# A change to a kernel

A Trainium2 kernel in raw Bass. Each change is traced through the code before it is run; then its result is given, and at the end why.

## The inputs

From the reference program:

~~~python
kernel_name = 'mk_gps_d2_gnn_r8_2fac3e'
~~~

The reference program's inputs, by name, type and shape:

~~~text
x: float32 [6250, 256]
src: int32 [106250]
dst: int32 [106250]
L0_gnn_W_left: float32 [512, 256]
L0_gnn_b_left: float32 [256]
L0_gnn_W_right: float32 [256, 256]
L0_mix_w_qkv: float32 [1536, 256]
L0_mix_w_out: float32 [256, 512]
L0_mix_b_out: float32 [256]
L0_ffn_Wr: float32 [256, 8]
L0_ffn_br: float32 [8]
L0_ffn_W1: float32 [8, 256, 256]
L0_ffn_b1: float32 [8, 256]
L0_ffn_g1: float32 [8, 256]
L0_ffn_be1: float32 [8, 256]
L0_ffn_m1: float32 [8, 256]
L0_ffn_v1: float32 [8, 256]
L0_ffn_W2: float32 [8, 256, 256]
L0_ffn_b2: float32 [8, 256]
L0_ffn_g2: float32 [8, 256]
L0_ffn_be2: float32 [8, 256]
L0_ffn_m2: float32 [8, 256]
L0_ffn_v2: float32 [8, 256]
L0_ffn_Wo: float32 [8, 256, 256]
L0_ffn_bo: float32 [8, 256]
L1_gnn_W: float32 [256, 256]
L1_gnn_b: float32 [256]
L1_gnn_mag_w: float32 [1, 256]
L1_gnn_mag_b: float32 [1]
L1_gnn_attn_w: float32 [1, 512]
L1_mix_W_qkv: float32 [256, 384]
L1_mix_W_out: float32 [128, 256]
L1_mix_b_out: float32 [256]
L1_ffn_router_w: float32 [8, 256]
L1_ffn_w1: float32 [8, 256, 256]
L1_ffn_b1: float32 [8, 256]
L1_ffn_w2: float32 [8, 256, 256]
L1_ffn_b2: float32 [8, 256]
~~~

## The kernel

This version passes the check below. Parts that the changes do not touch are left out, as marked.

~~~python
from contextlib import ExitStack
import concourse.bass as bass
from concourse import mybir
F32 = mybir.dt.float32
F16 = mybir.dt.float16
I32 = mybir.dt.int32
ALU = mybir.AluOpType
ACT = mybir.ActivationFunctionType
AX = mybir.AxisListType.X
P = 128
N = 6250
E = 106250
D = 256
KD = D // P
T = 125
NT = N // T
PAIRS = NT // 2
TP = 2 * T
CH = 18
WIN = CH * P
# ... lines 21 to 26 left out
HD0 = 64
# ... lines 28 to 32 left out
LN_EPS = 1e-5
# ... lines 34 to 36 left out
def col(ap, n):
    return ap.unsqueeze(2).to_broadcast([ap.shape[0], ap.shape[1], n])
def mid(ap, n):
    return ap.unsqueeze(1).to_broadcast([ap.shape[0], n, ap.shape[1]])
ROOT_STEPS = 11
def inverse_root(dve, step, y, x, t):
    step(dve.tensor_scalar(t.bitcast(I32), x.bitcast(I32), 1, None, ALU.logical_shift_right))
    step(dve.tensor_scalar(y.bitcast(I32), t.bitcast(I32), -1.0, float(0x5F3759DF), ALU.mult, ALU.add))
    for _ in range(3):
        step(dve.tensor_tensor(t, y, y, ALU.mult))
        step(dve.scalar_tensor_tensor(t, t, -0.5, x, ALU.mult, ALU.mult))
        step(dve.scalar_tensor_tensor(y, t, 1.5, y, ALU.add, ALU.mult))
def gps_kernel(nc, a, out):
    ctx = ExitStack()
    with ctx:
        def sb(name, shape, dt=F32):
            return ctx.enter_context(nc.sbuf_tensor(name, shape, dt))
        def sem(name):
            return ctx.enter_context(nc.semaphore(name))
# ... lines 56 to 60 left out
        xtab = nc.dram_tensor("xtab", (N, 2 * D), F16).ap()
        xnT_d = nc.dram_tensor("xnT_d", (P, KD, N), F32).ap()
# ... lines 63 to 72 left out
        kT_all = sb("kT_all", [P, N])
        v_all = sb("v_all", [T, NT, HID1])
        ring = sb("ring", [P, 2, CH, ROW1])
# ... lines 76 to 79 left out
        srcw = sb("srcw", [P, NT * CH], I32)
        relw = sb("relw", [P, NT * CH])
        idx = sb("idx", [P, 2, CH], I32)
        ident = sb("ident", [P, P])
        ones = sb("ones", [P, P])
        ones16 = sb("ones16", [P, 1], F16)
        zeros = sb("zeros", [P, 512])
        iota = sb("iota", [P, T])
        thr = sb("thr", [P, NT])
# ... lines 89 to 108 left out
        flag = sb("flag", [1, 1], I32)
        ht_all = sb("ht_all", [T, NT])
        iota8 = sb("iota8", [T, EX])
        fl = sb("fl", [P, 4])
        lay = sb("lay", [P, 512])
        nothing = sb("nothing", [1, 96])
        xin = sb("xin", [T, 2, D])
        xT = sb("xT", [P, KD, TP])
        base = sb("base", [T, 2, D])
        st = sb("st", [T, 2, 6])
        mv = sb("mv", [T, 2, 2])
        rs = sb("rs", [T, 2])
        nb = sb("nb", [T, 2])
# ... lines 122 to 129 left out
        sm = sb("sm", [T, 24, 2])
# ... lines 131 to 133 left out
        ps = [ctx.enter_context(nc.psum_tensor(f"ps{i}", [P, 512], F32)) for i in range(8)]
# ... lines 135 to 139 left out
        wkvT = f2[:, 2048:2048 + 2 * KV0].rearrange("p (k d) -> p k d", k=KD)
# ... lines 141 to 145 left out
        load_experts0 = sem("load_experts0")
        load_experts1 = sem("load_experts1")
# ... lines 148 to 153 left out
        asum = kT_all[:, 648:649]
        bfull = kT_all[:, 656:656 + 2 * T].rearrange("p (t n) -> p t n", t=2)
        magb = kT_all[0:T, 910:911]
        wright = kT_all[:, 1024:1024 + 2 * D].rearrange("p (k d) -> p k d", k=KD)
        wmean = kT_all[:, 1600:1632]
        bnt = kT_all[:, 1664:1664 + 64].rearrange("p (l v n) -> p l v n", l=2, v=2)
        dst_all = v_all[:, :, :].rearrange("p t d -> p (t d)")[:, 0:850].bitcast(I32)
        dstf = v_all[:, :, :].rearrange("p t d -> p (t d)")[:, 900:985]
# ... lines 162 to 170 stand in the diff
        for k in range(KD):
            for g in range(2):
                turns.append((wkvT[:, k, 512 * g:512 * g + 512],
                              [(wqkv0[:, 4 + 4 * g + r, k * P:k * P + P], P) for r in range(4)]))
# ... lines 175 to 187 left out
        def carry(engine):
# ... lines 189 to 191 left out
            if engine.engine == nc.gpsimd.engine:
                return engine.tensor_tensor(target, nothing[0:1, 0:1], nothing[0:1, 1:2], ALU.add)
            return engine.memset(target, 0.0)
# ... lines 195 to 200 stand in the diff
        turned_copied = sem("turned_copied")
        s_dve = sem("setup_dve")
        s_count = sem("setup_counted")
# ... lines 204 to 206 left out
        s_match = sem("setup_matches")
        windows = sem("windows_loaded")
        nslow_zero = sem("nslow_zero")
        with nc.Block() as block:
            @block.sync
            def _(sp):
# ... lines 213 to 242 left out
                sp.dma_start(Wo[:, :, :, :], a["L0_ffn_Wo"].rearrange("e (k p) d -> p e k d", p=P)).then_inc(load_experts0, 16)
                sp.wait_ge(zeroed, 1)
                for k in range(PAIRS):
# ... lines 246 to 257 stand in the diff
                pool.memset(ident[:, :], 0.0).then_inc(made, 1)
                pool.memset(ones[:, :], 1.0).then_inc(made, 1)
                pool.memset(nothing[:, 0:2], 0.0).then_inc(made, 1)
                pool.memset(ones16[:, :], 1.0).then_inc(made, 1)
                pool.memset(hrow[:, :, D:D + 1], 1.0).then_inc(made, 1)
                pool.iota(idx[:, 0, 0:1], pattern=[[0, 1]], base=0, channel_multiplier=0).then_inc(made, 1)
                pool.iota(kT_all[:, 2000:2000 + T].bitcast(I32), pattern=[[1, T]], base=0, channel_multiplier=0).then_inc(made, 1)
                pool.iota(kT_all[:, 2200:2200 + NT].bitcast(I32), pattern=[[T, NT]], base=0, channel_multiplier=0).then_inc(made, 1)
                pool.wait_ge(made, 8)
# ... lines 267 to 269 left out
            def _(dve):
                n = [0]
                def step(ins):
                    n[0] += 1
                    ins.then_inc(s_dve, 1)
                    dve.wait_ge(s_dve, n[0])
# ... lines 276 to 311 left out
                step(dve.tensor_reduce(asum, asq, AX, ALU.add))
                dve.tensor_copy(bfull, col(bcol, T)).then_inc(s_count, 1)
# ... lines 314 to 316 left out
                step(dve.tensor_copy(c3[:, 0:1], magb))
                step(dve.tensor_copy(asum, ps[5][:, 16:17]))
                inverse_root(dve, step, hbound[:, :], asum, asq[:, 0:1])
# ... lines 320 to 338 stand in the diff
                pe.wait_ge(s_count, 1)
                pe.matmul(ps[4][0:1, 0:NT], ones[0:T, 0:1], cnt, start=True, stop=True).then_inc(s_norm, 1)
                pe.wait_ge(load_setup, 16 * setup_loads[0])
                for g, (target, sources) in enumerate(turns):
# ... lines 343 to 345 left out
                    for src, r in sources:
                        last = pe.transpose(ps[g % 4][:, at:at + r], src, ident[0:r, 0:r])
                        at += r
                    last.then_inc(turned, 1)
                pe.wait_ge(s_count, 2)
                for k in range(KD):
                    for o in range(2):
                        pe.matmul(ps[5][:, 2 * k:2 * k + 2], gnnW[:, o, k * P:k * P + P], acol[:, :, o],
                                  start=(o == 0), stop=(o == 1))
# ... lines 355 to 367 stand in the diff
        xTp = [xT[:, :, 0:T], xT[:, :, T:TP]]
        a_load = [sem("a_x_loaded_0"), sem("a_x_loaded_1")]
        a_norm = sem("a_stats_mean")
        a_root = sem("a_root_steps")
        a_nb = sem("a_shift")
        a_xn = sem("a_xn")
        a_hi = sem("a_hi")
        a_lo = sem("a_lo")
        a_tab = sem("a_table_stored")
        a_tr = sem("a_turned")
        a_xT = sem("a_xT")
        a_xTs = sem("a_xT_stored")
        a_kv = sem("a_kv")
        a_k = sem("a_k_copied")
        a_sq = sem("a_squares")
        a_ms = sem("a_mean_squares")
        a_r = sem("a_kv_var_product")
        a_v = sem("a_v_scaled")
        a_dots = sem("a_dots")
# ... lines 387 to 430 stand in the diff
                    for u in range(2):
                        t = i * 2 + u
                        pool.wait_ge(a_hi, t + 1)
                        pool.tensor_tensor(x16[:, u, D:2 * D], xn[:, u, :], x16[:, u, 0:D], ALU.subtract)\
# ... lines 435 to 517 stand in the diff
            def _(dve):
                dve.memset(dsb, 0.0).then_inc(f_copied, 1)
                dve.wait_ge(f_copied, 1)
                for h in range(2):
                    r = slice(HD0 * h, HD0 * h + HD0)
                    dve.tensor_scalar(dsb[r, :, r], ps[6][r, :].rearrange("p (q d) -> p q d", q=4)[:, :, r],
                                      1.0 / N, None, ALU.mult).then_inc(f_copied, 1)
                dve.wait_ge(f_product, 1)
                for g in range(2):
                    dve.tensor_copy(gsb[:, 2 * g:2 * g + 2, :].rearrange("p q d -> p (q d)"), ps[g][:, :])\
                        .then_inc(f_copied, 1)
# ... lines 529 to 534 stand in the diff
                for q in range(4):
                    last = pe.matmul(ps[q // 2][:, (q % 2) * D:(q % 2) * D + D], dsb[:, q, :], woutT[:, q, :],
                                     start=True, stop=True)
                last.then_inc(f_product, 1)
                pe.wait_ge(f_copied, 5)
                for k in range(KD):
                    for q in range(4):
# ... lines 542 to 547 stand in the diff
                for w, name in ((W1, "L0_ffn_W1"), (W2, "L0_ffn_W2")):
                    sp.dma_start(w[:, :, :, :], a[name].rearrange("e (k p) d -> p e k d", p=P))\
                        .then_inc(load_experts0, 16)
# ... lines 551 to 567 left out
        with nc.Block() as block:
# ... lines 569 to 596 left out
            def _(dve):
                with flagged(dve):
                    with dve.Fori(0, NT) as t:
                        done = [0]
                        def step(ins, before=t * G_TILE):
                            done[0] += 1
                            ins.then_inc(g_dve, 1)
                            dve.wait_ge(g_dve, before + done[0])
# ... lines 605 to 706 left out
        tmpp = zeros[0:T, :].rearrange("p (u d) -> p u d", u=2)
        smp = sb("smp", [T, 8, 2])
        stp = sb("stp", [T, 2, 6])
        mvp = sb("mvp", [T, 2, 2])
        wE = sb("wE", [T, 2, EX])
# ... lines 712 to 756 stand in the diff
                def load_front(i):
                    wait(sp, made, 1)
                    wait(sp, b_hn, 2 * i)
                    sp.dma_start(base[:, :, :], pair_rows(nslow_d, i)).then_inc(b_base, 16)
                    wait(sp, made, 1)
                    wait(sp, b_xb, i)
                    sp.dma_start(xin[:, :, :], pair_rows(a["x"], i)).then_inc(b_x, 16)
                    wait(sp, made, 1)
                    wait(sp, b_lin, i)
                    sp.dma_start(xT[:, :, :], xnT_d[:, :, bass.ds(i * TP, TP)]).then_inc(b_xT, 16)
# ... lines 767 to 778 left out
                def body(j, front, post, ahead):
                    if post:
                        store_x2(j - 1)
                    if ahead:
                        load_front(j + 2)
                    if post:
                        store_h(j - 1)
# ... lines 786 to 794 left out
            def _(pool):
                def gather(i):
                    for u in range(2):
                        t = i * 2 + u
                        wait(pool, b_seg, t - 1)
                        wait(pool, b_rows[u], 16 * CH * i)
                        pool.tensor_copy(idx[:, u, :], srcw[:, bass.ds(t * CH, CH)]).then_inc(b_idx, 1)
                        wait_apart(pool, b_idx, t + 1)
                        for c in range(CH):
                            pool.indirect_dma_start(
                                ring16[:, u, c, 0:2 * D], None, xtab,
                                bass.IndirectOffsetOnAxis(ap=idx[:, u, c:c + 1], axis=0)).then_inc(b_rows[u], 16)
                gather(0)
                with pool.Fori(1, PAIRS) as i:
# ... lines 809 to 815 stand in the diff
                            last = pe.matmul(ps[bank][:, m * D:m * D + TP], w[:, e, k, m * P:m * P + P],
                                             rhs[:, k, :], start=(k == 0), stop=(k == KD - 1))
                    last.then_inc(done, 1)
                def segment_sums(i):
                    for u in range(2):
                        t = i * 2 + u
                        wait(pe, b_rows[u], 16 * CH * (i + 1))
# ... lines 823 to 837 left out
                def linear(i):
                    wait(pe, b_xT, 16 * (i + 1))
                    wait(pe, b_hnT, i + 1)
                    for u in range(2):
                        for k in range(2 * KD):
                            src = xT if k < KD else hnT
# ... lines 844 to 872 left out
                def keys_values(p):
                    wait(pe, b_x2T, p + 1)
                    for k in range(KD):
                        pe.matmul(ps[6][:, 0:TP], wqkv1[:, k, HID1:2 * HID1], x2T[:, k, :],
                                  start=(k == 0), stop=(k == KD - 1))
                    for u in range(2):
                        for k in range(KD):
                            pe.matmul(ps[6][0:T, TP + u * HID1:TP + u * HID1 + HID1],
                                      x2T[:, k, u * T:u * T + T], wqkv1[:, k, 2 * HID1:3 * HID1],
                                      start=(k == 0), stop=(k == KD - 1))
                    for u in range(2):
                        for k in range(KD):
                            last = pe.matmul(ps[6][0:T, KV_EXT + 3 * u:KV_EXT + 3 * u + 3],
                                             x2T[:, k, u * T:u * T + T], wg3[:, k, :],
                                             start=(k == 0), stop=(k == KD - 1))
                    last.then_inc(b_kv, 1)
# ... lines 889 to 899 left out
                def body(j, front, post, ahead):
                    fronts = {0: segment_sums, 2: turn_mean, 3: linear, 5: turn_x1, 6: logits, 7: turn_weights,
                              8: expert_biases}
                    posts = {1: turn_x2, 2: keys_values, 4: raw_h}
                    def slot(s):
                        if post and s in posts:
                            posts[s](j - 1)
                        if front and s in fronts:
                            fronts[s](j + 1)
                    wait(pe, b_in, j + 1)
                    wait(pe, b_h1, 2 * EX * j)
                    hidden(W1, uT, 0, 2, b_A)
                    slot(0)
                    for e in range(EX):
                        n = EX * j + e
                        if e + 1 < EX:
                            wait(pe, b_h1, 2 * n + 2)
                            hidden(W1, uT, e + 1, 2, b_A)
                        wait(pe, b_h1, 2 * n + 2)
                        wait(pe, b_h2, 2 * n)
                        hidden(W2, h1, e, 3, b_B)
                        if e:
                            out_of(j, e - 1)
                        slot(e + 1)
                    out_of(j, EX - 1)
                def out_of(j, e):
# ... lines 926 to 928 left out
                    for u in range(2):
                        for k in range(KD):
                            last = pe.matmul(ps[4 + e % 2][0:T, u * D:u * D + D], h2[:, k, u * T:u * T + T],
# ... lines 932 to 937 stand in the diff
            @block.scalar
            def _(act):
                def copy_mean(i):
                    wait(act, b_hnTp, i + 1)
                    act.copy(hnT[:, :, :], turned_pair(7)).then_inc(b_hnT, 1)
                def normalize_x1(i):
                    wait(act, b_nb, i + 1)
                    for u in range(2):
                        act.activation(xn[:, u, :], xf[:, u, :], ACT.Identity, bias=nb[:, u:u + 1],
                                       scale=rs[:, u:u + 1]).then_inc(b_u, 1)
# ... lines 948 to 986 left out
                def body(j, front, post, ahead):
                    fronts = {2: copy_mean, 4: normalize_x1, 5: copy_x1, 8: copy_weights}
                    posts = {0: normalize_x2, 1: copy_x2, 2: copy_keys_values, 3: magnitude_exp}
                    def slot(s):
                        if post and s in posts:
                            posts[s](j - 1)
                        if front and s in fronts:
                            fronts[s](j + 1)
                    relu(j, 0, 2, 0, h1, b_A, b_B, EX * j, b_h1)
                    slot(0)
                    for e in range(EX):
                        n = EX * j + e
                        if e + 1 < EX:
                            relu(j, e + 1, 2, 0, h1, b_A, b_B, n + 1, b_h1)
                            if e + 1 == EX - 1 and front:
                                router_exp(j + 1)
                                hand_on(j + 1)
                        elif front:
                            copy_weights(j + 1)
                        relu(j, e, 3, 1, h2, b_B, b_Y, n, b_h2)
                        if e + 1 < EX:
                            slot(e + 1)
# ... lines 1009 to 1020 left out
            def _(dve):
# ... lines 1022 to 1104 left out
                def squares(p):
                    wait(dve, b_hr, p + 1)
                    wait(dve, b_h, 3 * p)
                    dve.tensor_tensor(tmpp[:, :, :], bank2(6), mid(gb[:, :], 2), ALU.add).then_inc(b_hb, 1)
                    wait(dve, b_hb, p + 1)
                    wait(dve, b_x2Tp, p + 1)
                    for u in range(2):
                        dve.tensor_tensor_reduce(xnp[:, u, :], tmpp[:, u, :], tmpp[:, u, :], 1.0, 0.0, ALU.mult,
                                                 ALU.add, smp[:, 1, u:u + 1]).then_inc(b_ss, 1)
                def scaled_h(p):
                    wait(dve, b_ss, 2 * p + 2)
                    steps = [0]
                    def step(ins):
                        steps[0] += 1
                        ins.then_inc(b_normp, 1)
                        dve.wait_ge(b_normp, POST_STEPS * p + NORM_STEPS + steps[0])
# ... lines 1121 to 1323 left out
        with nc.Block() as block:
# ... lines 1325 to 1368 left out
            def _(dve):
                with flagged(dve):
                    with dve.Fori(0, NT) as t:
                        done = [0]
                        def step(ins, before=t * I_TILE):
                            done[0] += 1
                            ins.then_inc(i_dve, 1)
                            dve.wait_ge(i_dve, before + done[0])
# ... lines 1377 to 1450 left out
        with nc.Block() as block:
            @block.sync
            def _(sp):
# ... lines 1454 to 1463 left out
                def store(p):
                    wait(sp, made, 1)
                    wait(sp, c_acc, 2 * EX * (p + 1))
                    sp.dma_start(pair_rows(out, p), x4).then_inc(c_out, 16)
                def body(j, front, post, ahead):
                    if post:
                        store(j - 1)
                    if ahead:
                        load_front(j + 2)
# ... lines 1473 to 1478 left out
            def _(pool):
                def gather(i):
                    for u in range(2):
                        t = i * 2 + u
                        wait(pool, c_agg, t - 1)
                        wait(pool, c_rows[u], 16 * CH * i)
                        pool.tensor_copy(idx[:, u, :], srcw[:, bass.ds(t * CH, CH)]).then_inc(c_idx, 1)
                        wait_apart(pool, c_idx, t + 1)
                        for c in range(CH):
                            pool.indirect_dma_start(
                                ring[:, u, c, :], None, htab,
                                bass.IndirectOffsetOnAxis(ap=idx[:, u, c:c + 1], axis=0)).then_inc(c_rows[u], 16)
                gather(0)
                with pool.Fori(1, PAIRS) as i:
# ... lines 1493 to 1499 stand in the diff
                    wait(pe, c_E, CH * t)
                    pe.transpose(ps[3][0:T, 0:P], vm[:, u, :], ident[:, :]).then_inc(c_vT, 1)
                def shift_row(i, u):
                    wait(pe, c_dg, 2 * i + u + 1)
                    pe.matmul(ps[3][:, P:P + T], ones[0:T, :], dg[:, u, :], start=True, stop=True).then_inc(c_row, 1)
# ... lines 1505 to 1542 left out
                def hidden(j, e):
                    wait(pe, c_g, 2 * (EX * j + e) - 2)
                    bank = 2 if e % 2 == 0 else 6
# ... lines 1546 to 1550 left out
                def body(j, front, post, ahead):
# ... lines 1552 to 1556 left out
                    for e in range(EX):
                        n = EX * j + e
                        src = h1 if e % 2 == 0 else h2
# ... lines 1560 to 1595 left out
                    stage(0)
                for u in range(2):
                    turn_max(1, u)
# ... lines 1599 to 1604 stand in the diff
                def edge_exp(i, u):
                    t = 2 * i + u
                    wait(act, c_row, t + 1)
                    wait(act, c_vm, t + 1)
                    for c in range(CH):
                        act.activation(big[:, u, c, :], ps[3][:, P:P + T], ACT.Exp,
                                       bias=ring[:, u, c, D + 1:D + 2]).then_inc(c_E, 1)
# ... lines 1612 to 1634 left out
                def gelu(j, e):
# ... lines 1636 to 1638 left out
                    bank = 2 if e % 2 == 0 else 6
# ... lines 1640 to 1643 left out
                def body(j, front, post, ahead):
                    for e in range(5):
                        gelu(j, e)
                    if ahead:
                        edge_exp(j + 2, 0)
                    if front:
                        tanh(j + 1)
                    gelu(j, 5)
                    if front:
                        normalize_x3(j + 1)
                    gelu(j, 6)
                    if front:
                        copy_x3(j + 1)
                    gelu(j, 7)
                    if front:
                        router_exp(j + 1)
                        hand_on(j + 1)
                        copy_weights(j + 1)
                    if ahead:
                        edge_exp(j + 2, 1)
# ... lines 1664 to 1671 left out
            def _(dve):
                def steps(semaphore, before):
                    done = [0]
                    def step(ins):
                        done[0] += 1
                        ins.then_inc(semaphore, 1)
                        dve.wait_ge(semaphore, before + done[0])
# ... lines 1679 to 1698 left out
                def shift(i, u):
# ... lines 1700 to 1887 left out
~~~

## The check

Each version is built for the chip and then run in the instruction-level simulator with its race detector on. The run must end, and the outputs must be finite and agree with the reference within bounds. A version can fail by a data race, a semaphore race, a deadlock, NaN or inf, wrong values, a read of memory that it has not written, or a refusal by the build. The simulator fills memory that was never written with NaN and refuses most reads of bytes that still belong to an earlier tile. The race detector takes semaphore waits and drains, with what follows from them, as order. Queue order serves between TensorE's matmuls and transposes, except in the row-tile case below; on another engine it does not order a compute instruction's write after an earlier compute instruction's read, whatever the distance. It also counts as data races, when nothing orders them, two engines on one PSUM bank and 32-partition quadrant, reads included; two matmuls from different row tiles of one tiling mode into one bank and quadrant; and two Pool instructions in which different Q7 cores both read or both write the same 16 partitions, the cores being counted from each operand's start partition. A wait on an engine's compute instruction covers its earlier compute instructions. Most reads of SBUF or PSUM bytes last written under another tensor's name are refused, padding included.

## Change 1, to the kernel above

~~~diff
--- before.py
+++ after.py
@@ -162,9 +162,9 @@
         cnt = v_all[:, :, :].rearrange("p t d -> p (t d)")[:, 1000:1050]
         startf = v_all[:, :, :].rearrange("p t d -> p (t d)")[0:1, 1100:1150]
         starti = v_all[:, :, :].rearrange("p t d -> p (t d)")[0:1, 1200:1250].bitcast(I32)
-        dstw = ring[:, 0, :, :].rearrange("p c d -> p (c d)")[:, 0:NT * CH].bitcast(I32)
-        ge = ring[:, 0, :, :].rearrange("p c d -> p (c d)")[:, 1000:1000 + NT * CH]
-        lt = ring[:, 0, :, :].rearrange("p c d -> p (c d)")[:, 2000:2000 + NT * CH]
+        dstw = kT_all[:, 4500:4500 + NT * CH].bitcast(I32)
+        ge = kT_all[:, 1600:1600 + NT * CH]
+        lt = kT_all[:, 2600:2600 + NT * CH]
         cmp = ring[0:T, :, :, :].rearrange("p u c d -> p (u c d)")[:, 0:NT * 85]\
             .rearrange("p (t s) -> p t s", t=NT)
         turns = []
@@ -195,6 +195,45 @@
         def wait_apart(engine, semaphore, value):
             engine.wait_ge(semaphore, value)
             return carry(engine)
+        def wait(engine, semaphore, value):
+            if not isinstance(value, int) or value > 0:
+                engine.wait_ge(semaphore, value)
+        def bank2(n):
+            return ps[n][0:T, :].rearrange("p (u d) -> p u d", u=2)
+        def turned_pair(n):
+            return ps[n][:, 0:KD * TP].rearrange("p (k n) -> p k n", k=KD)
+        def transpose_pair(pe, bank, src):
+            for u in range(2):
+                for k in range(KD):
+                    last = pe.transpose(ps[bank][:, k * TP + u * T:k * TP + u * T + T],
+                                        src[:, u, k * P:k * P + P], ident[0:T, 0:T])
+            return last
+        NORM_STEPS = 5 + ROOT_STEPS
+        def norm(dve, x, s, m, v, w, y, shift, counted, n, free, done):
+            for u in range(2):
+                dve.bn_stats(s[:, u, :], x[:, u, :]).then_inc(counted, 1)
+            wait_apart(dve, counted, n + 2)
+            for u in range(2):
+                dve.bn_aggr(m[:, u, :], s[:, u, :]).then_inc(counted, 1)
+            dve.wait_ge(counted, n + 4)
+            if free is not None:
+                wait(dve, *free)
+            dve.tensor_scalar(v, m[:, :, 1], LN_EPS, None, ALU.add).then_inc(counted, 1)
+            dve.wait_ge(counted, n + 5)
+            steps = [0]
+            def step(ins):
+                steps[0] += 1
+                ins.then_inc(counted, 1)
+                dve.wait_ge(counted, n + 5 + steps[0])
+            inverse_root(dve, step, y, v, w)
+            dve.scalar_tensor_tensor(shift, m[:, :, 0], -1.0, y, ALU.mult, ALU.mult).then_inc(done, 1)
+        LAST = PAIRS - 1
+        def pipeline(engine, body):
+            body(0, True, False, True)
+            with engine.Fori(1, LAST - 1) as j:
+                body(j, True, True, True)
+            body(LAST - 1, True, True, False)
+            body(LAST, False, True, False)
         made = sem("made")
         zeroed = sem("zeroed")
         turned = sem("turned")
@@ -246,12 +285,6 @@
                     sp.dma_start(nslow_d[k * TP:k * TP + TP, :].rearrange("(u p) d -> p u d", u=2), zeros[0:T, :].rearrange("p (u d) -> p u d", u=2))\
                         .then_inc(nslow_zero, 16)
                 sp.wait_ge(s_start, 1)
-                with sp.Fori(0, NT) as t:
-                    start = sp.value_load(starti[0:1, bass.ds(t, 1)], min_val=0, max_val=E - WIN)
-                    sp.dma_start(srcw[:, bass.ds(t * CH, CH)],
-                                 a["src"][bass.ds(start, WIN)].rearrange("(p c) -> p c", p=P)).then_inc(windows, 16)
-                    sp.dma_start(dstw[:, bass.ds(t * CH, CH)],
-                                 a["dst"][bass.ds(start, WIN)].rearrange("(p c) -> p c", p=P)).then_inc(windows, 16)
                 sp.wait_ge(nslow_zero, 16 * PAIRS)
             @block.gpsimd
             def _(pool):
@@ -320,19 +353,6 @@
                 step(dve.tensor_tensor(hbound[:, :], hbound[:, :], asum, ALU.mult))
                 step(dve.tensor_scalar(hbound[:, :], hbound[:, :], 1.51, 1.0, ALU.mult, ALU.add))
                 step(dve.tensor_scalar(nbound[:, :], hbound[:, :], -1.0, None, ALU.mult))
-                dve.wait_ge(windows, 32 * NT)
-                step(dve.tensor_copy(relw[:, :], dstw))
-                rel3 = relw[:, :].rearrange("p (t c) -> p t c", t=NT)
-                step(dve.tensor_tensor(rel3, rel3, col(thr[:, :], CH), ALU.subtract))
-                step(dve.tensor_scalar(ge, relw[:, :], 0.0, None, ALU.is_ge))
-                step(dve.tensor_scalar(lt, relw[:, :], float(T), None, ALU.is_lt))
-                step(dve.tensor_tensor(ge, ge, lt, ALU.mult))
-                dve.tensor_reduce(fl[:, 0:1], ge, AX, ALU.add).then_inc(s_count, 1)
-                dve.wait_ge(s_match, 1)
-                step(dve.tensor_scalar(fl[:, 1:2], ps[6][:, 0:1], float(E), None, ALU.not_equal))
-                step(dve.tensor_scalar(fl[:, 2:3], fl[:, 1:2], -1.0, 1.0, ALU.mult, ALU.add))
-                step(dve.tensor_scalar(relw[:, :], relw[:, :], fl[:, 2:3], fl[:, 1:2], ALU.mult, ALU.subtract))
-                step(dve.tensor_copy(flag[:, :], fl[0:1, 1:2]))
             @block.tensor
             def _(pe):
                 pe.wait_ge(made, 9)
@@ -355,13 +375,12 @@
                 for o in range(2):
                     pe.matmul(ps[5][0:T, 8:10], bfull[:, o, :], acol[:, :, o], start=(o == 0), stop=(o == 1))
                 pe.matmul(ps[5][:, 16:17], ones[:, :], asum, start=True, stop=True).then_inc(s_a, 1)
-                pe.wait_ge(s_count, 3)
-                pe.matmul(ps[6][:, 0:1], ones[:, :], fl[:, 0:1], start=True, stop=True).then_inc(s_match, 1)
         sq = big[0:T, :, :, :].rearrange("p u c d -> p u (c d)")[:, :, 0:KV0]
         kc = ring[0:T, 0, :, :].rearrange("p c d -> p (c d)")[:, 0:1024].rearrange("p (u d) -> p u d", u=2)
         vc = ring[0:T, 0, :, :].rearrange("p c d -> p (c d)")[:, 1024:2048].rearrange("p (u d) -> p u d", u=2)
         x16 = ring[0:T, 1, :, :].rearrange("p c d -> p (c d)")[:, 0:512].bitcast(F16)\
             .rearrange("p (u d) -> p u d", u=2)
+        vr = v_all[:, :, :].rearrange("p t d -> p (t d)")[:, 2048:3072].rearrange("p (u d) -> p u d", u=2)
         rk = ring[0:T, 1, :, :].rearrange("p c d -> p (c d)")[:, 600:640].rearrange("p (u d) -> p u d", u=2)
         rk8, rk8y, rk8t = (ring[0:T, 1, :, :].rearrange("p c d -> p (c d)")[:, n:n + 16]
                            .rearrange("p (u d) -> p u d", u=2) for n in (700, 716, 732))
@@ -387,44 +406,74 @@
         with nc.Block() as block:
             @block.sync
             def _(sp):
-                with sp.Fori(0, PAIRS) as i:
+                def load(i):
+                    for u in range(2):
+                        wait(sp, made, 1)
+                        wait(sp, a_xn, 2 * i - 1 + u)
+                        sp.dma_start(xin[:, u, :], a["x"][bass.ds((2 * i + u) * T, T), :]).then_inc(a_load[u], 16)
+                def window(t):
+                    start = sp.value_load(starti[0:1, bass.ds(t, 1)], min_val=0, max_val=E - WIN)
+                    sp.dma_start(srcw[:, bass.ds(t * CH, CH)],
+                                 a["src"][bass.ds(start, WIN)].rearrange("(p c) -> p c", p=P)).then_inc(windows, 16)
+                    sp.dma_start(dstw[:, bass.ds(t * CH, CH)],
+                                 a["dst"][bass.ds(start, WIN)].rearrange("(p c) -> p c", p=P)).then_inc(windows, 16)
+                def store(i):
                     for u in range(2):
                         t = i * 2 + u
-                        sp.wait_ge(made, 1)
-                        sp.wait_ge(a_xn, t - u)
-                        sp.dma_start(xin[:, u, :], a["x"][bass.ds(t * T, T), :]).then_inc(a_load[u], 16)
-                    for u in range(2):
-                        t = i * 2 + u
-                        sp.wait_ge(made, 1)
-                        sp.wait_ge(a_lo, t + 1)
-                        sp.wait_ge(a_hi, t + 1)
+                        wait(sp, made, 1)
+                        wait(sp, a_lo, t + 1)
+                        wait(sp, a_hi, t + 1)
                         sp.dma_start(xtab[bass.ds(t * T, T), :], x16[:, u, :]).then_inc(a_tab, 16)
-                        sp.wait_ge(made, 1)
-                        sp.wait_ge(a_xT, t + 1)
+                        wait(sp, made, 1)
+                        wait(sp, a_xT, t + 1)
                         sp.dma_start(xnT_d[:, :, bass.ds(t * T, T)], xTp[u]).then_inc(a_xTs, 16)
+                def body(i):
+                    load(i + 1)
+                    window(2 * i)
+                    window(2 * i + 1)
+                    store(i)
+                load(0)
+                body(0)
+                with sp.Fori(1, LAST) as i:
+                    body(i)
+                window(2 * LAST)
+                window(2 * LAST + 1)
+                store(LAST)
                 sp.wait_ge(a_tab, 16 * NT)
                 sp.wait_ge(a_xTs, 16 * NT)
             @block.scalar
             def _(act):
-                with act.Fori(0, PAIRS) as i:
+                def normalize(i):
                     for u in range(2):
                         t = i * 2 + u
-                        act.wait_ge(a_nb, i + 1)
-                        act.wait_ge(a_lo, t - u)
-                        act.wait_ge(a_tr, t - u)
+                        wait(act, a_nb, i + 1)
+                        wait(act, a_lo, t - 1)
+                        wait(act, a_tr, t - 1)
                         act.activation(xn[:, u, :], xin[:, u, :], ACT.Identity, bias=nb[:, u:u + 1],
                                        scale=rs[:, u:u + 1]).then_inc(a_xn, 1)
-                        act.wait_ge(a_tab, 16 * (t - u))
-                        act.wait_ge(a_xn, t + 1)
+                        wait(act, a_tab, 16 * (t - 1))
+                        wait(act, a_xn, t + 1)
                         act.copy(x16[:, u, 0:D], xn[:, u, :]).then_inc(a_hi, 1)
-                    for u in range(2):
-                        t = i * 2 + u
-                        act.wait_ge(a_kv, t + 1)
-                        act.wait_ge(a_ms, t - u)
-                        act.activation(sq[:, u, 0:512], ps[2 * u][0:T, :], ACT.Square).then_inc(a_sq, 1)
-                        act.activation(sq[:, u, 512:1024], ps[2 * u + 1][0:T, :], ACT.Square).then_inc(a_sq, 1)
-                        act.wait_ge(a_dots, t - u)
-                        act.copy(kc[:, u, :], ps[2 * u][0:T, :]).then_inc(a_k, 1)
+                def squares(i, u):
+                    t = i * 2 + u
+                    wait(act, a_kv, t + 1)
+                    wait(act, a_ms, t - 1)
+                    act.activation(sq[:, u, 0:512], ps[2 * u][0:T, :], ACT.Square).then_inc(a_sq, 1)
+                    act.activation(sq[:, u, 512:1024], ps[2 * u + 1][0:T, :], ACT.Square).then_inc(a_sq, 1)
+                    wait(act, a_dots, t - 1)
+                    act.copy(kc[:, u, :], ps[2 * u][0:T, :]).then_inc(a_k, 1)
+                    wait(act, a_v, t - 1)
+                    act.copy(vr[:, u, :], ps[2 * u + 1][0:T, :]).then_inc(a_k, 1)
+                def body(i):
+                    squares(i, 0)
+                    normalize(i + 1)
+                    squares(i, 1)
+                normalize(0)
+                body(0)
+                with act.Fori(1, LAST) as i:
+                    body(i)
+                squares(LAST, 0)
+                squares(LAST, 1)
             @block.gpsimd
             def _(pool):
                 with pool.Fori(0, PAIRS) as i:
@@ -435,83 +484,101 @@
                             .then_inc(a_lo, 1)
             @block.vector
             def _(dve):
-                with dve.Fori(0, PAIRS) as i:
+                def moments(i):
+                    for u in range(2):
+                        wait(dve, a_load[u], 16 * (i + 1))
+                    norm(dve, xin, st, mv, sm[:, 14, :], sm[:, 15, :], rs[:, :], nb[:, :], a_norm, NORM_STEPS * i,
+                         (a_xn, 2 * i), a_nb)
+                def copy_turned(i):
+                    for u in range(2):
+                        t = i * 2 + u
+                        wait(dve, a_tr, t + 1)
+                        wait(dve, a_xTs, 16 * (t - 1))
+                        wait(dve, a_kv, t - 1)
+                        dve.tensor_copy(xTp[u], ps[4 + u][:, 0:2 * T].rearrange("p (k n) -> p k n", k=KD))\
+                            .then_inc(a_xT, 1)
+                def scale_values(i):
+                    for u in range(2):
+                        wait(dve, a_sq, 4 * i + 2 * u + 2)
+                        dve.tensor_reduce(rk[:, u, 0:16], sq[:, u, :].rearrange("p (h d) -> p h d", d=HD0),
+                                          AX, ALU.add).then_inc(a_ms, 1)
+                    wait(dve, a_ms, 2 * i + 2)
+                    dve.tensor_scalar(rk[:, :, 0:16], rk[:, :, 0:16], 1.0 / HD0, LN_EPS, ALU.mult, ALU.add)\
+                        .then_inc(a_r, 1)
+                    wait(dve, a_r, 2 * i + 1)
+                    dve.tensor_tensor(rk8, rk[:, :, 0:8], rk[:, :, 8:16], ALU.mult).then_inc(a_r, 1)
+                    wait(dve, a_r, 2 * i + 2)
                     done = [0]
                     def step(ins):
                         done[0] += 1
                         ins.then_inc(a_root, 1)
-                        dve.wait_ge(a_root, (2 * ROOT_STEPS + 1) * i + done[0])
-                    for u in range(2):
-                        dve.wait_ge(a_load[u], 16 * (i + 1))
-                        dve.bn_stats(st[:, u, :], xin[:, u, :]).then_inc(a_norm, 1)
-                    wait_apart(dve, a_norm, 4 * i + 2)
-                    for u in range(2):
-                        dve.bn_aggr(mv[:, u, :], st[:, u, :]).then_inc(a_norm, 1)
-                    dve.wait_ge(a_norm, 4 * i + 4)
-                    dve.wait_ge(a_xn, 2 * i)
-                    step(dve.tensor_scalar(sm[:, 14, :], mv[:, :, 1], LN_EPS, None, ALU.add))
-                    inverse_root(dve, step, rs[:, :], sm[:, 14, :], sm[:, 15, :])
-                    dve.scalar_tensor_tensor(nb[:, :], mv[:, :, 0], -1.0, rs[:, :], ALU.mult, ALU.mult)\
-                        .then_inc(a_nb, 1)
-                    for u in range(2):
-                        t = i * 2 + u
-                        dve.wait_ge(a_tr, t + 1)
-                        dve.wait_ge(a_xTs, 16 * (t - u))
-                        dve.wait_ge(a_kv, t - u)
-                        dve.tensor_copy(xTp[u], ps[4 + u][:, 0:2 * T].rearrange("p (k n) -> p k n", k=KD))\
-                            .then_inc(a_xT, 1)
-                    for u in range(2):
-                        dve.wait_ge(a_sq, 4 * i + 2 * u + 2)
-                        dve.tensor_reduce(rk[:, u, 0:16], sq[:, u, :].rearrange("p (h d) -> p h d", d=HD0),
-                                          AX, ALU.add).then_inc(a_ms, 1)
-                    dve.wait_ge(a_ms, 2 * i + 2)
-                    dve.tensor_scalar(rk[:, :, 0:16], rk[:, :, 0:16], 1.0 / HD0, LN_EPS, ALU.mult, ALU.add)\
-                        .then_inc(a_r, 1)
-                    dve.wait_ge(a_r, 2 * i + 1)
-                    dve.tensor_tensor(rk8, rk[:, :, 0:8], rk[:, :, 8:16], ALU.mult).then_inc(a_r, 1)
-                    dve.wait_ge(a_r, 2 * i + 2)
+                        dve.wait_ge(a_root, ROOT_STEPS * i + done[0])
                     inverse_root(dve, step, rk8y, rk8, rk8t)
-                    dve.wait_ge(a_dots, 2 * i)
-                    for u in range(2):
+                    wait(dve, a_dots, 2 * i)
+                    for u in range(2):
+                        wait(dve, a_k, 4 * i + 2 * u + 2)
                         dve.tensor_tensor(vc[:, u, :].rearrange("p (h d) -> p h d", d=HD0),
-                                          ps[2 * u + 1][0:T, :].rearrange("p (h d) -> p h d", d=HD0),
+                                          vr[:, u, :].rearrange("p (h d) -> p h d", d=HD0),
                                           col(rk8y[:, u, :], HD0), ALU.mult).then_inc(a_v, 1)
+                def body(i):
+                    moments(i + 1)
+                    scale_values(i)
+                    copy_turned(i + 1)
+                moments(0)
+                copy_turned(0)
+                body(0)
+                with dve.Fori(1, LAST) as i:
+                    body(i)
+                scale_values(LAST)
             @block.tensor
             def _(pe):
-                pe.matmul(ps[6][:, :], zeros[:, 0:P], zeros[:, :], start=True, stop=False,
-                          skip_group_check=True)
-                with pe.Fori(0, PAIRS) as i:
+                def turn(i):
                     for u in range(2):
                         t = i * 2 + u
-                        pe.wait_ge(a_xn, t + 1)
-                        pe.wait_ge(a_xT, t - u)
+                        wait(pe, a_xn, t + 1)
+                        wait(pe, a_xT, t - 1)
                         for k in range(KD):
                             last = pe.transpose(ps[4 + u][:, k * T:k * T + T], xn[:, u, k * P:k * P + P],
                                                 ident[0:T, 0:T])
                         last.then_inc(a_tr, 1)
+                def keys_values(i):
                     for u in range(2):
                         t = i * 2 + u
-                        pe.wait_ge(a_xT, t + 1)
-                        pe.wait_ge(a_k, t - u)
-                        pe.wait_ge(a_v, t - u)
+                        wait(pe, a_xT, t + 1)
+                        wait(pe, a_k, 2 * (t - 1))
                         for half in range(2):
                             for k in range(KD):
                                 last = pe.matmul(ps[2 * u + half][0:T, :], xTp[u][:, k, :],
                                                  wkvT[:, k, 512 * half:512 * half + 512],
                                                  start=(k == 0), stop=(k == KD - 1))
                         last.then_inc(a_kv, 1)
+                def dots(i):
                     for u in range(2):
                         t = i * 2 + u
-                        pe.wait_ge(a_k, t + 1)
-                        pe.wait_ge(a_v, t + 1)
+                        wait(pe, a_k, 2 * t + 2)
+                        wait(pe, a_v, t + 1)
                         for q in range(4):
                             last = pe.matmul(ps[6][:, q * P:q * P + P], vc[:, u, q * P:q * P + P],
                                              kc[:, u, q * P:q * P + P], start=False, stop=False,
                                              skip_group_check=True)
                         last.then_inc(a_dots, 1)
-        dsb = ring[:, 0, :, :].rearrange("p c d -> p (c d)")[:, 0:512].rearrange("p (q d) -> p q d", q=4)
-        gsb = ring[:, 0, :, :].rearrange("p c d -> p (c d)")[:, 512:1536].rearrange("p (q d) -> p q d", q=4)
+                pe.matmul(ps[6][:, :], zeros[:, 0:P], zeros[:, :], start=True, stop=False,
+                          skip_group_check=True)
+                turn(0)
+                keys_values(0)
+                turn(1)
+                with pe.Fori(1, LAST) as i:
+                    keys_values(i)
+                    turn(i + 1)
+                    dots(i - 1)
+                keys_values(LAST)
+                dots(LAST - 1)
+                dots(LAST)
+        dsb = kT_all[:, 0:512].rearrange("p (q d) -> p q d", q=4)
+        gsb = kT_all[:, 512:1536].rearrange("p (q d) -> p q d", q=4)
         f_copied = sem("f_copied")
+        f_steps = sem("f_window_steps")
+        f_found = sem("f_edges_counted")
         f_product = sem("f_product")
         with nc.Block() as block:
             @block.vector
@@ -529,6 +596,24 @@
                 dve.wait_ge(f_product, 2)
                 dve.tensor_tensor(WL[:, 0:KD, :], WL[:, 0:KD, :], ps[2][:, :].rearrange("p (k d) -> p k d", k=KD),
                                   ALU.add).then_inc(f_copied, 1)
+                n = [0]
+                def f_step(ins):
+                    n[0] += 1
+                    ins.then_inc(f_steps, 1)
+                    dve.wait_ge(f_steps, n[0])
+                dve.wait_ge(windows, 32 * NT)
+                f_step(dve.tensor_copy(relw[:, :], dstw))
+                rel3 = relw[:, :].rearrange("p (t c) -> p t c", t=NT)
+                f_step(dve.tensor_tensor(rel3, rel3, col(thr[:, :], CH), ALU.subtract))
+                f_step(dve.tensor_scalar(ge, relw[:, :], 0.0, None, ALU.is_ge))
+                f_step(dve.tensor_scalar(lt, relw[:, :], float(T), None, ALU.is_lt))
+                f_step(dve.tensor_tensor(ge, ge, lt, ALU.mult))
+                dve.tensor_reduce(fl[:, 0:1], ge, AX, ALU.add).then_inc(f_found, 1)
+                dve.wait_ge(s_match, 1)
+                f_step(dve.tensor_scalar(fl[:, 1:2], ps[7][:, 0:1], float(E), None, ALU.not_equal))
+                f_step(dve.tensor_scalar(fl[:, 2:3], fl[:, 1:2], -1.0, 1.0, ALU.mult, ALU.add))
+                f_step(dve.tensor_scalar(relw[:, :], relw[:, :], fl[:, 2:3], fl[:, 1:2], ALU.mult, ALU.subtract))
+                f_step(dve.tensor_copy(flag[:, :], fl[0:1, 1:2]))
             @block.tensor
             def _(pe):
                 pe.wait_ge(f_copied, 3)
@@ -542,6 +627,8 @@
                         last = pe.matmul(ps[2][:, k * D:k * D + D], wqkv0[:, q, k * P:k * P + P], gsb[:, q, :],
                                          start=(q == 0), stop=(q == 3))
                 last.then_inc(f_product, 1)
+                pe.wait_ge(f_found, 1)
+                pe.matmul(ps[7][:, 0:1], ones[:, :], fl[:, 0:1], start=True, stop=True).then_inc(s_match, 1)
             @block.sync
             def _(sp):
                 sp.wait_ge(f_product, 2)
@@ -712,45 +799,6 @@
         ext = sb("ext", [T, 2, 3])
         KV_EXT = TP + 2 * HID1
         CNT = 504
-        def wait(engine, semaphore, value):
-            if not isinstance(value, int) or value > 0:
-                engine.wait_ge(semaphore, value)
-        def bank2(n):
-            return ps[n][0:T, :].rearrange("p (u d) -> p u d", u=2)
-        def turned_pair(n):
-            return ps[n][:, 0:KD * TP].rearrange("p (k n) -> p k n", k=KD)
-        def transpose_pair(pe, bank, src):
-            for u in range(2):
-                for k in range(KD):
-                    last = pe.transpose(ps[bank][:, k * TP + u * T:k * TP + u * T + T],
-                                        src[:, u, k * P:k * P + P], ident[0:T, 0:T])
-            return last
-        NORM_STEPS = 5 + ROOT_STEPS
-        def norm(dve, x, s, m, v, w, y, shift, counted, n, free, done):
-            for u in range(2):
-                dve.bn_stats(s[:, u, :], x[:, u, :]).then_inc(counted, 1)
-            wait_apart(dve, counted, n + 2)
-            for u in range(2):
-                dve.bn_aggr(m[:, u, :], s[:, u, :]).then_inc(counted, 1)
-            dve.wait_ge(counted, n + 4)
-            if free is not None:
-                wait(dve, *free)
-            dve.tensor_scalar(v, m[:, :, 1], LN_EPS, None, ALU.add).then_inc(counted, 1)
-            dve.wait_ge(counted, n + 5)
-            steps = [0]
-            def step(ins):
-                steps[0] += 1
-                ins.then_inc(counted, 1)
-                dve.wait_ge(counted, n + 5 + steps[0])
-            inverse_root(dve, step, y, v, w)
-            dve.scalar_tensor_tensor(shift, m[:, :, 0], -1.0, y, ALU.mult, ALU.mult).then_inc(done, 1)
-        LAST = PAIRS - 1
-        def pipeline(engine, body):
-            body(0, True, False, True)
-            with engine.Fori(1, LAST - 1) as j:
-                body(j, True, True, True)
-            body(LAST - 1, True, True, False)
-            body(LAST, False, True, False)
         with nc.Block() as block:
             @block.sync
             def _(sp):
@@ -809,7 +857,6 @@
                     gather(i)
             @block.tensor
             def _(pe):
-                pe.wait_ge(load_experts0, 48)
                 def hidden(w, rhs, e, bank, done):
                     for m in range(KD):
                         for k in range(KD):
@@ -932,6 +979,7 @@
                                              Wo[:, e, k, :], start=(k == 0), stop=(k == KD - 1))
                     last.then_inc(b_Y, 1)
                 front_all(0)
+                pe.wait_ge(load_experts0, 48)
                 pipeline(pe, body)
                 for stage in (turn_x2, keys_values, raw_h):
                     stage(LAST)
@@ -1493,7 +1541,6 @@
                     gather(i)
             @block.tensor
             def _(pe):
-                pe.wait_ge(load_experts1, 64)
                 def turn_max(i, u):
                     t = 2 * i + u
                     wait(pe, c_vm, t + 1)
@@ -1599,6 +1646,7 @@
                     shift_row(1, u)
                     if u == 0:
                         weighted_sums(1, u)
+                pe.wait_ge(load_experts1, 64)
                 pipeline(pe, body)
             @block.scalar
             def _(act):
~~~

### Trace

1. Diff, in order.
 - `dstw`, `ge`, `lt` move from `ring` to `kT_all` columns 4500:5400, 1600:2500 and 2600:3500.
 - The helpers `wait`, `bank2`, `norm`, `pipeline` and `LAST` are defined earlier.
 - The setup block loses the window DMAs and the match count.
 - `vr` is new, at `v_all` 2048:3072.
 - Block A (sp, act, dve, pe) becomes a software pipeline with `t - 1` waits in place of `t - u`. `a_k` now counts 2 per tile.
 - `dsb` and `gsb` move to `kT_all` 0:512 and 512:1536.
 - The f block gains the match count, with `f_steps`, `f_found` and `ps[7]`.
 - The `load_experts0` and `load_experts1` waits move behind the front stages.

2. Can the moved views collide? N = 6250, so `dstw` ends at 5400, inside `kT_all`. `gsb` ends at 1536 and `ge` starts at 1600. `gsb` overlaps `bfull` and `wright`, and `ge` overlaps `wmean` and `bnt`. The printed reads of `bfull` are in setup. The uses of `wright`, `wmean` and `bnt` are in left-out lines, so nothing is concluded there. `vr` at 2048:3072 lies clear of `starti` (1200:1250), which block A still reads through `value_load`. `vr` is written by `act.copy(vr[:, u, :], ps[2 * u + 1][0:T, :])` before dve reads it behind `wait(dve, a_k, 4 * i + 2 * u + 2)`. Tile 2i+u finishes its two copies at 2(2i+u)+2 = 4i+2u+2, so that count is exact.

3. Are the windows complete before `dstw` is read? There are 50 windows of 32 each. sp issues tiles 0 and 1 in `body(0)`, 2 to 47 in the loop (LAST = 24, i = 1..23), and 48 and 49 after it. The f block has `dve.wait_ge(windows, 32 * NT)`, which asks for the full total of 1600. The match product goes to `ps[7]` behind `f_found`, and dve reads it behind `s_match`. This closes.

4. sp loads: `wait(sp, a_xn, 2 * i - 1 + u)`. For load(1), u = 0 the value is 1, the normalization of tile 0; for u = 1 it is 2. `xin[:, u]` is therefore free. `norm` finished its read before `a_nb`, on which act waited.

5. Block A, act. The order is normalize(0); body(0) = squares(0,0), normalize(1), squares(0,1); then body(1) = squares(1,0), normalize(2), squares(1,1). The waits in normalize(1), tile 2, are `a_nb` 2, `a_lo` 1, `a_tr` 1, `a_tab` 16 and act's own `a_xn` 3. dve supplies `a_nb` 2 in body(0) through moments(1), which needs `a_xn` 2 from normalize(0). This proceeds.

6. A side question is whether `a_tab` 16 identifies tile 0's store. sp may have issued both store(0) DMAs, tiles 0 and 1, on the single semaphore `a_tab`. The old wait for tile 2 was `16 * (t - u)` = 32, the total of both. The new wait is 16. The Trainium skill's DMA page says that two DMAs in flight sharing a semaphore can fill each other's count, and that a queue does not order completion. A rewrite of `x16[:, 0, 0:D]` can then pass before tile 0's store has landed. `a_xTs` with `16 * (t - 1)` in `copy_turned` has the same shape. This is a possible fault, and whether it shows depends on how the two completions interleave.

7. Block A, pe. The order is `turn(0)`, `keys_values(0)`, `turn(1)`, then per trip `keys_values(i)`, `turn(i + 1)`, `dots(i - 1)`. First trip, i = 1:
 - keys_values(1) tiles 2 and 3 wait `a_xT` 3 and 4, and `a_k` 2 and 4. `a_k` reaches 4 once squares(0,1) has made both copies. `a_xT` 4 comes from copy_turned(1) in dve body(0).
 - dve body(0) first runs scale_values(0), whose `a_sq` 2 and 4 come from squares(0,0) and (0,1). Both passed, since their `a_dots` values -1 and 0 are skipped.
 - So keys_values(1) completes and `a_kv` reaches 4.
 - turn(2), tile 4: `wait(pe, a_xn, t + 1)` is 5. `a_xn` has been incremented by normalize(0) and normalize(1), so it is 4. The fifth increment comes from normalize(2), tile 4.
 - Only after turn(2) does dots(0) run and raise `a_dots` for tiles 0 and 1.

8. Act body(1), against step 7. squares(1,0) has t = 2: `a_kv` 3 is met; `a_ms` 1 is met by scale_values(0); the two Square activations run. Then `wait(act, a_dots, t - 1)` asks for 1. In the loop, `value` is a register expression, so `wait` emits it. The only increments of `a_dots` are in `dots`, and dots(0) is behind turn(2) on pe. turn(2) needs `a_xn` 5 from normalize(2), which is behind squares(1,0) on act.

9. Could another line break the ring? `a_xn` is incremented only in `normalize`, and the printed calls put normalize(2) after squares(1, 0). `dots` before the loop is never called: the helpers called there are only turn(0), keys_values(0), turn(1). Each engine has one instruction stream, so neither wait can be passed by later work. The skill's TensorE page allows pulling LDWEIGHTS ahead, but MATMULs stay in program order, so dots(0) cannot overtake the turn(2) transposes. The cycle act squares(1,0) → pe dots(0) → pe turn(2) → act normalize(2) → act squares(1,0) stands, with `a_dots` = 0 and `a_xn` = 4.

10. Do the other engines feed it? dve body(1) begins with moments(2), which waits for xin loads that sp issues after `a_xn` 3 and 4. It then reaches scale_values(1) and needs `a_sq` 8, which never comes, because squares(1,1) is behind normalize(2). None of this raises `a_dots`. Pool's `a_lo` waits on `a_hi` and stops at 4.

11. Remaining places. The `load_experts0` wait still precedes `pipeline(pe, body)`, the first printed user of W1. The `load_experts1` wait likewise still precedes its `pipeline` call. The added `ps[7]` use is separated by block ends from block A's banks 0 to 6. These close, apart from the left-out front stages.

12. Weighing. The unordered store counts of step 6 are a possible race in the tile 2 normalization. The ring of step 8 is independent of timing: with `a_dots` wanted at 1 and `a_xn` wanted at 5, act and pe stop on every schedule in the first loop trip. The forecast is that the run stops in block A with engines waiting on each other.

Verdict before the run: it deadlocks (chance of passing: 3 in 100).

### Result

The version failed with a semaphore race.

~~~text
SemaphoreRace: Activation (I-595) waits for semaphore $124 a_table_stored >= 16, which can be met by SP (I-391) (incremented it to 16) and also by SP (I-398) (incremented it to 32): on hardware the wait may pass after either.
~~~

## Trying a fix

Step 6 found this fault: the message's `a_table_stored` is `a_tab`, whose 16 the Activation wait takes from either SP store. `a_xTs` is mended alike, both returning to `16 * (t - u)`. The separate ring of step 8 is opened by putting `dots(i - 1)` before `turn(i + 1)`.

~~~diff
--- before.py
+++ after.py
@@ -452,5 +452,5 @@
                         act.activation(xn[:, u, :], xin[:, u, :], ACT.Identity, bias=nb[:, u:u + 1],
                                        scale=rs[:, u:u + 1]).then_inc(a_xn, 1)
-                        wait(act, a_tab, 16 * (t - 1))
+                        wait(act, a_tab, 16 * (t - u))
                         wait(act, a_xn, t + 1)
                         act.copy(x16[:, u, 0:D], xn[:, u, :]).then_inc(a_hi, 1)
@@ -494,5 +494,5 @@
                         t = i * 2 + u
                         wait(dve, a_tr, t + 1)
-                        wait(dve, a_xTs, 16 * (t - 1))
+                        wait(dve, a_xTs, 16 * (t - u))
                         wait(dve, a_kv, t - 1)
                         dve.tensor_copy(xTp[u], ps[4 + u][:, 0:2 * T].rearrange("p (k n) -> p k n", k=KD))\
@@ -570,6 +570,6 @@
                 with pe.Fori(1, LAST) as i:
                     keys_values(i)
+                    dots(i - 1)
                     turn(i + 1)
-                    dots(i - 1)
                 keys_values(LAST)
                 dots(LAST - 1)
~~~

Each store wait now counts every store of earlier pairs, and the stores of the current pair are ordered after the counted ones. `dots(i - 1)` needs only `a_k` 4i and `a_v` 2i, both supplied before `copy_turned(i)` lets `keys_values(i)` finish, so `squares(i, 0)` proceeds. `store(i)` does not depend on `normalize(i + 1)`, so no new ring forms there. The remaining risk is a hidden fault in left-out lines, such as the front stages now ahead of the expert waits. Chance of passing: 82 in 100.

The patched version passed the check.

The patched version passed, though not on a chip. The store waits cure the race with more order than needed: at u = 0, rewriting `x16[:, 0]` or `xTp[0]` also waits for the other half's last store, so that overlap of the change is given up at both waits. Neither the `a_xTs` hunk nor the moved `dots(i - 1)` was run alone, so the run does not prove that either was required. The forecast's remark on front stages rests on left-out lines.

## Why change 1 failed

A wait for part of a DMA semaphore's total is sound only if every uncounted increment is ordered after the wait, or after the increments it counted. Tile 1's store is neither: its waits in `store(0)` need nothing behind Activation's wait. Before the change `16 * (t - u)` asked for the total of the earlier pairs, and the next store needed `a_hi`, raised behind that wait.

A chip could be harmed too. The Trainium skill's DMA page says that two DMAs in flight on one semaphore can fill each other's count, and that nothing orders DMAs across the 16 engines. `act.copy` could then overwrite `x16[:, 0, 0:D]` while tile 0's store still reads it. That harm was not run.

The trace in hindsight. Step 6 reached the cause but wrote "whether it shows depends on how the two completions interleave". The checker needs no bad interleaving: two increments that can each meet the wait suffice. Step 12 then ranked it below the ring. The racing wait is in `normalize(1)`, called from Activation's `body(0)`, while the blocking `a_dots` wait is in `squares(1, 0)` of `body(1)`. The printed call order puts the race first.

The ring of steps 7 to 9 holds on a recount, but no run reached it. The patched version lacks it, since `dots(i - 1)` now follows `keys_values(i)` and precedes `turn(i + 1)`.

To carry over. When a wait on a DMA semaphore is loosened from the total issued to an earlier count, check whether a second DMA on that semaphore can already be in flight. If it can, and nothing orders it after the wait or after the counted increments, expect the checker to report a semaphore race at that wait. Where the engine reaches the wait and both DMAs can complete before anything stops, rank that race ahead of a deadlock found later in the same engine's stream.
